# A change to a kernel

A Trainium2 kernel in Tile. Each change is traced through the code before it is run; then its result is given, and at the end why.

## The inputs

The reference program's inputs, by name, type and shape:

~~~text
L0_attn_hidden_states: float32 [8, 512, 256]
L0_attn_attention_mask: float32 [4, 256]
L0_attn_rel_embeddings: float32 [128, 256]
L0_attn_Wq: float32 [256, 256]
L0_attn_bq: float32 [256]
L0_attn_Wk: float32 [256, 256]
L0_attn_bk: float32 [256]
L0_attn_Wv: float32 [256, 256]
L0_attn_bv: float32 [256]
L0_attn_Wo: float32 [256, 256]
L0_attn_bo: float32 [256]
L0_attn_ln_scale: float32 [256]
L0_attn_ln_bias: float32 [256]
L0_ffn_W1: float32 [1024, 256]
L0_ffn_b1: float32 [1024]
L0_ffn_W2: float32 [256, 1024]
L0_ffn_b2: float32 [256]
L0_ffn_scale: float32 []
L1_attn_Wqkv: float32 [768, 256]
L1_attn_bqkv: float32 [768]
L1_attn_Wproj: float32 [256, 256]
L1_attn_bproj: float32 [256]
L1_ffn_router_weight: float32 [32, 256]
L1_ffn_router_bias: float32 [32]
L1_ffn_gate_w: float32 [32, 128, 256]
L1_ffn_up_w: float32 [32, 128, 256]
L1_ffn_down_w: float32 [32, 256, 128]
L1_ffn_shared_gate_w: float32 [256, 256]
L1_ffn_shared_up_w: float32 [256, 256]
L1_ffn_shared_down_w: float32 [256, 256]
~~~

## The kernel

This version passes the check below. Parts that the changes do not touch are left out, as marked.

~~~python
from collections import deque
from contextlib import ExitStack
from functools import partial
import numpy as np
import concourse.bass as bass
import concourse.tile as tile
from concourse import mybir
from concourse._compat import with_exitstack
from concourse.masks import make_identity
F32 = mybir.dt.float32
I32 = mybir.dt.int32
U32 = mybir.dt.uint32
# ... lines 13 to 15 left out
PSUM = bass.MemoryType.PSUM
DRAM = bass.MemoryType.DRAM
P = 128
B, S, H = 8, 512, 256
NT = S // P
NK = H // P
NH, HD = 16, 16
# ... lines 23 to 31 left out
NE = 32
TOPK = 4
# ... lines 34 to 37 left out
NS = NTOK * TOPK // P + NE
TILES = 8
ROW = 264
def _batch_norm_stats(nc, pool, tiles, eps, mhalf):
    n = len(tiles)
    mv = pool.tile([P, n, 2], F32, tag=f"mv{n}", name="mv")
    for i, t in enumerate(tiles):
# ... lines 45 to 56 left out
        self.nc, self.pattern, self.n = nc, pattern, 0
    def __call__(self, out, in_):
        on = self.pattern[self.n % len(self.pattern)]
        self.n += 1
        if on == "a":
            self.nc.scalar.copy(out, in_)
        else:
            self.nc.vector.tensor_copy(out, in_)
def _transpose_rows(nc, psum, evac, outT, tiles, ident):
    n = len(tiles)
    for k in range(NK):
        pt = psum.tile([P, S], F32, tag="misc", name="pt")
        for i, t in enumerate(tiles):
            nc.tensor.transpose(pt[:, i * P : (i + 1) * P], t[:, k * P : (k + 1) * P], ident)
        evac(outT[:, k, :], pt[:, : n * P])
def _l0_attention(nc, tc, a, x, ident, mhalf, carry, prefetch):
    with ExitStack() as ctx:
        pool = lambda name, bufs, **kw: ctx.enter_context(tc.tile_pool(name=name, bufs=bufs, **kw))
        wp = pool("a_w", 1)
        dram = pool("a_dram", 1, space=DRAM)
        ps_a = pool("a_psa", 2, space=PSUM)
        ps_s = pool("a_pss", 2, space=PSUM)
        ps_t = pool("a_pst", 2, space=PSUM)
        ps_c = pool("a_psc", 1, space=PSUM)
        ps_m = pool("a_psm", 1, space=PSUM)
        evac = _Evacuate(nc)
        wqk = carry.tile([P, 2, NK, NH, 32], F32, tag="w1", name="wqk")
        wq, wk = wqk[:, 0], wqk[:, 1]
        wv = wp.tile([P, NK, H], F32, tag="wv", name="wv")
        wo = carry.tile([P, NC, H], F32, tag="wo", name="wo")
        posw = carry.tile([P, 2, NG, W], F32, tag="w2", name="pos")
        posc, posp = posw[:, 0], posw[:, 1]
        bias = wp.tile([P, 4, NG], F32, tag="bias", name="bias")
        xns = [carry.tile([P, NT, H], F32, tag=f"xn{n}", name=f"xn{n}") for n in range(3)]
        xnT = carry.tile([P, NK, S], F32, tag="xnT0", name="xnT")
        def load(b):
            nc.sync.dma_start(x[b], a["x"][b].rearrange("(t p) c -> p t c", p=P))
        def misc(name):
            if now < 0:
                return ps_t.tile([P, S], F32, tag="pst", name=name)
            return ps_m.tile([P, S], F32, tag="misc", name=name)
        def busy(n, w):
            idle = misc("idle")
            for _ in range(n):
                nc.tensor.matmul(idle, w[:, :P], w[:, :S], start=True, stop=True)
        def turn(b, k):
            pt = misc("pt")
            for t in range(NT):
                nc.tensor.transpose(pt[:, t * P : (t + 1) * P], xns[b % 3][:, t, k * P : (k + 1) * P], ident)
            evac(xnT[:, k, :], pt)
        now = -1
        shift = [dram.tile([4 * P, 2 * W], F32, tag=f"shift{n}", name=f"shift{n}") for n in range(NSHIFT)]
        sm, rows = {}, {}
        vs = [wp.tile([P, NT, 2, NH // 2, 2 * HD], F32, tag=f"v{n}", name=f"v{n}") for n in range(2)]
        winc, cleared = [None] * (2 * NT), list(vs)
        for p in range(2):
            for i, width in ((0, S + 2 * P), (1, S + 3 * P)):
                w = wp.tile([P, 2, width], F32, tag=f"winc{i}{p}", name="winc")
                cleared.append(w)
                winc[2 * i + p], winc[2 * (NT - 1 - i) + p] = w[:, :, :S], w[:, :, width - S :]
        def values(b, t):
            pv = misc("pv")
            for k in range(NK):
                nc.tensor.matmul(
                    pv[:, :H], xnT[:, k, t * P : (t + 1) * P], wv[:, k, :], start=k == 0, stop=k == NK - 1
                )
            by_head = lambda w: w.rearrange("p (h d) -> p h d", d=HD)
            for o in range(2):
                s = slice(o * H // 2, (o + 1) * H // 2)
                nc.vector.tensor_tensor(
                    vs[b % 2][:, t, o, :, HD * o : HD * o + HD], by_head(pv[:, s]), by_head(rows["bv"][:, s]), ALU.add
                )
# ... lines 129 to 144 stand in the diff
                for m in (n, n + 1):
                    nc.scalar.activation(sm[b, g][m], pqs[n], AF.Identity, bias=bias[:, m, g : g + 1], scale=scale)
            return [partial(half, wq, 0, -SCALE), partial(half, wk, 2, 1.0)]
        first = projection(0, 0)
        with tc.tile_pool(name="a_pos", bufs=1) as pp:
            b_rows = {n: pp.tile([P, NH, 32], F32, tag=n, name=n) for n in ("bq", "bk")}
            relT = pp.tile([P, NK, P], F32, tag="relT", name="relT")
            oh = pp.tile([P, 2, W], F32, tag="oh", name="oh")
            tail = pp.tile([P, 2], F32, tag="tail", name="tail")
            nc.sync.dma_start(wk.rearrange("p k h e -> p k (h e)"), a["wk_pad"].rearrange("(k p) m -> p k m", p=P))
            nc.sync.dma_start(relT, a["relT"].rearrange("(k p) m -> p k m", p=P))
            nc.scalar.dma_start(b_rows["bk"].rearrange("p h e -> p (h e)"), a["bk_pad"].partition_broadcast(P))
            nc.sync.dma_start(wq.rearrange("p k h e -> p k (h e)"), a["wq_pad"].rearrange("(k p) m -> p k m", p=P))
            nc.scalar.dma_start(b_rows["bq"].rearrange("p h e -> p (h e)"), a["bq_pad"].partition_broadcast(P))
            nc.sync.dma_start(oh, a["onehot"].rearrange("t p w -> p t w"))
            nc.scalar.dma_start(tail, a["tail"])
            nc.sync.dma_start(wv, a["wv"].rearrange("(k p) m -> p k m", p=P))
            for name in ("bv", "bo", "ln_scale", "ln_bias"):
                rows[name] = (wp if name == "bv" else carry).tile([P, H], F32, tag=name, name=name)
            nc.sync.dma_start(rows["bv"], a["bv"].partition_broadcast(P))
            aside = wp.tile([P, 2, P], F32, tag="aside", name="aside")
            nc.sync.dma_start(aside[:, 0, :], a["later"])
            nc.sync.dma_start(aside[:, 1, :], a["earlier"])
            zeros = pp.tile([P, 8 * W], F32, tag="zeros", name="zeros")
            nc.gpsimd.memset(zeros, 0.0)
            for d in shift:
                nc.sync.dma_start(d.rearrange("(p q) w -> p (q w)", p=P), zeros)
            nc.sync.dma_start(wo, a["wo_rows"].rearrange("(g p) m -> p g m", p=P))
            for name in ("bo", "ln_scale", "ln_bias"):
                nc.sync.dma_start(rows[name], a[name].partition_broadcast(P))
            for b in range(1, 5):
                load(b)
            def normalized(pool, b):
                stats = []
                def measure(t):
                    stats.append(_batch_norm_stats(nc, pool, [x[b][:, i, :] for i in (t, t + 1)], 1e-5, mhalf))
                def norm(t):
                    for i in range(2):
                        _normalize(nc, xns[b % 3][:, t + i, :], x[b][:, t + i, :], *stats[t // 2], i)
                return [partial(f, t) for f in (measure, norm) for t in (0, 2)]
            ready = normalized(pp, 0)
            measure, norm = ready[:2], ready[2:]
            def position_keys(lhsT, out):
                ps = misc("pk_ps")
                keys = ps[:, :H].rearrange("p (h d) -> p h d", d=HD)
                for k in range(NK):
                    nc.tensor.matmul(keys, lhsT(k), wk[:, k, :, :HD], start=k == 0, stop=k == NK - 1)
                nc.vector.tensor_tensor(
                    out, keys, b_rows["bk"][:, :, :HD], ALU.add
                )
            pk = pp.tile([P, NH, 32], F32, tag="pk", name="pk")
            ends = []
            def products():
                for (w, name), e0 in (((wq, "bq"), HD), ((wk, "bk"), HD + 2)):
                    for n, f in enumerate(ends):
                        e = e0 + n
                        for part in (w[:, 0], w[:, 1], b_rows[name]):
                            prod = pp.tile([P, NH, HD], F32, tag="prod", name="prod", bufs=4)
                            nc.gpsimd.tensor_tensor(prod, part[:, :, :HD], f, ALU.mult)
                            nc.vector.tensor_reduce(
                                part[:, :, e : e + 1].rearrange("p h e -> p (h e)"), prod, AX.X, ALU.add
                            )
                            yield
            pb = ps_m.tile([P, S], F32, tag="misc", name="pb")
            def bias_columns(n, name, e):
                row = pp.tile([P, NH, 32], F32, tag=f"row{n}", name=f"row{n}")
                nc.scalar.copy(row, b_rows[name])
                nc.gpsimd.memset(row[:, :, e : e + 1], 1.0)
                for g in range(NG):
                    c = NG * n + g
                    nc.tensor.matmul(
                        pb[:, c : c + 1],
                        row[:, 4 * g : 4 * g + 4, :].rearrange("p h e -> p (h e)"),
                        ident[:, 0:1],
                        start=True,
                        stop=True,
                    )
            with tc.manual_schedule():
                nc.vector.memset(pk, 0.0)
                for w in cleared[:3]:
                    nc.vector.memset(w, 0.0)
                busy(3, zeros)
                measure[0]()
                for n, c in enumerate((P - 1, 0)):
                    f = pp.tile([P, NH, HD], F32, tag=f"end{n}", name=f"end{n}")
                    position_keys(lambda k: relT[:, k, c : c + 1].to_broadcast([P, P]), f)
                    ends.append(f)
                position_keys(lambda k: relT[:, k, :], pk[:, :, :HD])
                some = products()
                next(some)
                norm[0]()
                next(some)
                measure[1]()
                next(some)
                norm[1]()
                for g in range(NG):
                    for t, dst in ((0, posc), (1, posp)):
                        pe = ps_a.tile([P, S], F32, tag="psa", name="pe")
                        nc.tensor.matmul(
                            pe[:, :W], pk[:, 4 * g : 4 * g + 4, :].rearrange("p h e -> p (h e)"), oh[:, t, :], start=True, stop=True
                        )
                        nc.scalar.mul(dst[:, g, :], pe[:, :W], (1.0, -SCALE)[t])
                for t, dst in ((0, posc), (1, posp)):
                    nc.vector.tensor_copy(
                        dst[:, :, W - 1], tail[:, t : t + 1].to_broadcast([P, NG])
                    )
                for _ in range(3):
                    next(some)
                turn(0, 0)
                turn(0, 1)
                values(0, 0)
                values(0, 1)
                bias_columns(0, "bq", HD + 2)
                bias_columns(1, "bq", HD + 3)
                for _ in some:
# ... lines 260 to 269 stand in the diff
                for w in cleared[3:]:
                    nc.vector.memset(w, 0.0)
        sb = pool("a_sb", 2)
        ctx_ps = ps_c.tile([P, S], F32, tag="ctx", name="ctx_ps")
        def near(i):
            lo, hi = max(0, i - 1), min(NT, i + 2)
            return lo, hi, (lo - i + 1) * P, (hi - i + 1) * P
        steps = [(b, g, i, p) for b in range(B) for g in range(NG) for i in range(NT) for p in range(2)]
        wins, totals = {}, {}
        reads, adds = [], []
# ... lines 280 to 289 stand in the diff
            b, g, i, p = steps[u]
            s = sm[b, g]
            pas = [ps_a.tile([P, S], F32, tag="psa", name="pa") for j in range(2)]
            for t, (src, pos) in enumerate(((s[0], posc), (s[2], posp))):
                for pa, rs in zip(pas, heads(p)):
                    nc.tensor.matmul(
                        pa[:, t * W : (t + 1) * W], src[rs, i * P : (i + 1) * P], pos[rs, g, :], start=True, stop=True
                    )
                if t == 0 and between is not None:
                    between()
            st = sb.tile([P, 4, W], F32, tag="strip", name="strip", bufs=3)
            for j in range(2):
                nc.scalar.copy(st[:, 2 * j : 2 * j + 2, :].rearrange("p t w -> p (t w)"), pas[j])
            own = sb.tile([P, 2, 2, P], F32, tag="own", name="own", bufs=3)
            nc.gpsimd.tensor_tensor(
                own,
                aside.unsqueeze(2).to_broadcast([P, 2, 2, P]),
                st[:, :, W - 1 : W].rearrange("p (j t) o -> p t j o", t=2).to_broadcast([P, 2, 2, P]),
                ALU.mult,
            )
            d = shift[u % NSHIFT]
            nc.sync.dma_start(
                bass.AP(d.tensor, d.offset + P + 1, [[2 * W, P], [2 * W * P, 4], [1, W - 1]]), st[:, :, : W - 1]
            )
            wc = winc[u % (2 * NT)]
            wk_ = sb.tile([P, 2, WIN], F32, tag="winp", name="winp", bufs=8)
            def read():
                lo, hi, c0, c1 = near(i)
                for t, dst in ((1, wk_[:, :, c0:c1]), (0, wc[:, :, lo * P : hi * P])):
                    nc.sync.dma_start(
                        dst,
                        bass.AP(
                            d.tensor,
                            d.offset + t * 2 * W * P + P + c0,
                            [[2 * W - 1, P], [4 * W * P, 2], [1, c1 - c0]],
                        ),
                    )
            def add():
                for t, dst in ((1, wk_[:, :, P : 2 * P]), (0, wc[:, :, i * P : (i + 1) * P])):
                    nc.gpsimd.tensor_tensor(dst, dst, own[:, t], ALU.add)
            reads.append(read)
            adds.append(add)
            if len(reads) > 1:
                reads.pop(0)()
            if len(adds) > 2:
                adds.pop(0)()
            wins[u] = wc, wk_
        def products(n):
# ... lines 338 to 365 stand in the diff
            low = sb.tile([P, 1], F32, tag="low", name="low", bufs=6)
            nc.vector.tensor_tensor_reduce(e, sc, wins[n][0][:, j, :], 1.0, -LOW, ALU.add, ALU.min, low)
            r = 2 * p + j
            r = 2 * r + g % 2
            nc.scalar.activation(e, e, AF.Exp, bias=low, scale=-1.0, accum_out=totals[b, g // 2][:, i, r : r + 1])
            return e
        def turned(es):
            banks = [ps_t.tile([P, S], F32, tag="pst", name="et_ps") for _ in range(2)]
            for j, e in enumerate(es):
                for m in range(NT):
                    for f, bank in enumerate(banks):
                        rs, c = slice(64 * f, 64 * f + 64), (j * NT + m) * 64
                        nc.tensor.transpose(bank[:, c : c + 64], e[rs, m * P : (m + 1) * P], ident[rs, rs])
            et = sb.tile([P, 2, 2, NT, 64], F32, tag="et", name="et", bufs=4)
            for f, bank in enumerate(banks):
                nc.vector.tensor_copy(et[:, f].rearrange("p j m q -> p (j m q)"), bank)
            return [et[:, :, j] for j in range(2)]
        def weigh(n, ets, part):
            b, g, i, _ = steps[n]
            odd = g % 2 == 1
            for m in range(2 * part, 2 * part + 2):
                for r, et in enumerate(ets):
                    nc.tensor.matmul(
                        ctx_ps[32 * r : 32 * r + 32, i * P : (i + 1) * P],
                        vs[b % 2][:, m, g % 2, g // 2 * 4 + r, :],
                        et[:, :, m, :],
                        start=m == 0 and i == 0 and not odd,
                        stop=m == NT - 1 and odd,
                        skip_group_check=True,
                    )
            if part == 0 or i < NT - 1 or not odd:
                return
            c = carry.tile([P, S], F32, tag="cn", name="cn", bufs=2)
            nc.scalar.copy(c, ctx_ps)
            rec = sb.tile([P, NT, 8], F32, tag="rec", name="rec")
            nc.vector.reciprocal(rec, totals.pop((b, g // 2)))
            wide = sb.tile([P, NT, P], F32, tag="wide", name="wide", bufs=1)
            nc.gpsimd.tensor_copy(
                wide.rearrange("p i (r e) -> p i r e", e=HD), rec.unsqueeze(3).to_broadcast([P, NT, 8, HD])
            )
            quotients[b].append(partial(divide, b, c, wide))
        def divide(b, c, wide):
            spread = ps_m.tile([P, S], F32, tag="misc", name="spread")
            for i in range(NT):
                nc.tensor.transpose(spread[:, i * P : (i + 1) * P], wide[:, i, :], ident)
            nc.vector.tensor_tensor(c, c, spread, ALU.mult)
            cns[b].append(c)
        def finish(b):
            xn = xns[b % 3]
            stats = []
            def out(t, bank, pool):
                po = bank("po")
                for g in range(NC):
                    nc.tensor.matmul(
                        po[:, :H], cns[b][g][:, t * P : (t + 1) * P], wo[:, g, :], start=g == 0, stop=g == NC - 1
                    )
                nc.vector.tensor_tensor(xn[:, t, :], xn[:, t, :], po[:, :H], ALU.add)
                nc.gpsimd.tensor_tensor(xn[:, t, :], xn[:, t, :], rows["bo"], ALU.add)
            def measure(t, bank, pool):
                stats.append(_batch_norm_stats(nc, pool, [xn[:, i, :] for i in (t, t + 1)], 1e-7, mhalf))
            def norm(first, bank, pool):
                for t in (first, first + 1):
                    _normalize(nc, xn[:, t, :], xn[:, t, :], *stats[first // 2], t - first)
                    nc.gpsimd.tensor_tensor(xn[:, t, :], xn[:, t, :], rows["ln_scale"], ALU.mult)
                    nc.gpsimd.tensor_tensor(xn[:, t, :], xn[:, t, :], rows["ln_bias"], ALU.add)
                    nc.gpsimd.tensor_tensor(x[b][:, t, :], x[b][:, t, :], xn[:, t, :], ALU.add)
            return [*[partial(out, t) for t in range(NT)], *[partial(f, t) for f in (measure, norm) for t in (0, 2)]]
        plan, quotients = {}, {b: deque() for b in range(B)}
        def slot(steps, fs):
            for n, f in zip(steps, fs):
                plan.setdefault(n, []).append(f)
# ... lines 437 to 456 stand in the diff
                    load(3 + u)
                if u < AHEAD - 1:
                    busy(1, posc[:, 0:2].rearrange("p g w -> p (g w)"))
            es, ets = None, deque()
            for now in range(len(steps) + 3):
                n = now
                if n < len(steps):
                    b, g, i, p = steps[n]
                    if (i, p) == (0, 0):
                        if g % 2 == 0:
                            totals[b, g // 2] = sb.tile([P, NT, 8], F32, tag="totals", name="totals", bufs=2)
                    scs, parts = products(n)
                    parts.pop(0)()
                    more = parts.pop() if parts else None
                    if n + AHEAD < len(steps):
                        strips(n + AHEAD, more)
                    else:
                        if more is not None:
                            more()
# ... lines 476 to 485 stand in the diff
                    es = new
                if n % 2 and len(ets) >= 4:
                    four = [ets.popleft() for _ in range(4)]
                    weigh(n - 3, four, 0)
                elif n % 2 == 0 and n >= 4:
                    weigh(n - 4, four, 1)
                for f in plan.pop(n, ()):
                    f()
                for f in prefetch.get(n - len(steps), ()):
                    f(misc, sb)
            for n in sorted(plan):
                for f in plan[n]:
                    f()
    return rest
class _FFN:
    def __init__(self, nc, tc, a, x, ident, mhalf, carry, dram, rows):
        self.nc, self.tc, self.a, self.x, self.ident, self.mhalf = nc, tc, a, x, ident, mhalf
        self.carry, self.rows = carry, rows
        self.evac = _Evacuate(nc)
        self.b1 = carry.tile([P, NF], F32, tag="b1", name="b1")
        self.b2 = carry.tile([P, H], F32, tag="b2", name="b2")
        self.scale = carry.tile([P, 1], F32, tag="scale", name="scale")
        self.token_rows = [dram.tile([16, H], F32, tag=f"token_rows{n}", name=f"token_rows{n}") for n in range(2)]
        self.xn, self.xnT, self.stats, self.w = {}, {}, {}, {}
    def constants(self, *_):
        nc, a = self.nc, self.a
        nc.sync.dma_start(self.b1, a["b1_col"])
        nc.sync.dma_start(self.b2, a["b2"].partition_broadcast(P))
        nc.sync.dma_start(self.scale, a["lora_scale"].partition_broadcast(P))
    def load(self, *_):
        nc, a = self.nc, self.a
        self.w1 = self.carry.tile([P, NK, FF], F32, tag="w1", name="w1")
        nc.sync.dma_start(self.w1, a["w1T"].rearrange("(k p) m -> p k m", p=P))
    def load2(self, *_):
        nc, a = self.nc, self.a
        self.w2 = self.carry.tile([P, NF, H], F32, tag="w2", name="w2")
        nc.sync.dma_start(self.w2, a["w2T"].rearrange("(k p) m -> p k m", p=P))
    def prefetch(self):
        return {
            -200: [self.constants],
            -12: [self.load],
            -8: [partial(self.measure, 0)],
            -6: [partial(self.norm, 0)],
            -5: [partial(self.turn, 0, 0)],
            -4: [partial(self.turn, 0, 1)],
            -3: [self.spread_first],
            0: [self.load2],
        }
    def measure(self, b, bank, pool):
        self.stats[b] = _batch_norm_stats(
            self.nc, pool, [self.x[b][:, t, :] for t in range(NT)], 1e-5, self.mhalf
        )
    def norm(self, b, bank, pool):
        nc = self.nc
        xn = self.xn[b] = (pool if b else self.carry).tile([P, NT, H], F32, tag="xn" if b else "xn0", name="xn")
        for t in range(NT):
            _normalize(nc, xn[:, t, :], self.x[b][:, t, :], *self.stats[b], t)
            if t == 0:
                nc.sync.dma_start(self.token_rows[b % 2], xn[1:17, 0, :])
    def even_rows(self, b, half, pool, tag):
        even = pool.tile([P, 4, H], F32, tag=tag, name="even")
        rows = self.token_rows[b % 2].rearrange("(i two) c -> two i c", two=2)[0]
        self.nc.sync.dma_start(even, rows[4 * half : 4 * half + 4].partition_broadcast(P))
        return even
    def spread_first(self, *_):
        self.first = self.even_rows(0, 0, self.carry, "xn2")
    def spread(self, b, pool):
        even = [self.even_rows(b, 0, pool, "even0") if b else self.first, self.even_rows(b, 1, pool, "even1")]
        w1 = pool.tile([P, NK, FF], F32, tag="w1b", name="w1b")
        w2 = pool.tile([P, NF, H], F32, tag="w2b", name="w2b")
        self.w[b] = even, w1, w2
    def turn(self, b, k, bank, pool):
        nc = self.nc
        if k == 0:
            self.xnT[b] = (pool if b else self.carry).tile([P, NK, S], F32, tag="xnT" if b else "xnT0", name="xnT")
        xnT = self.xnT[b]
        pt = bank("pt")
        for t in range(NT):
            nc.tensor.transpose(pt[:, t * P : (t + 1) * P], self.xn[b][:, t, k * P : (k + 1) * P], self.ident)
        self.evac(xnT[:, k, :], pt)
        if k == NK - 1:
            self.odd = self.carry.tile([P, NK, 8], F32, tag="odd", name="odd", bufs=2)
            nc.vector.tensor_scalar(self.odd, xnT[:, :, 2:17:2], self.scale, None, ALU.mult)
    def fold(self, b, n):
        nc = self.nc
        even, w1, w2 = self.w[b]
        for i in range(4):
            if n < 2:
                cols = slice(i * H, (i + 1) * H)
# ... lines 575 to 587 left out
    def run(self, rest, after):
        nc, tc, x, rows = self.nc, self.tc, self.x, self.rows
        with ExitStack() as ctx:
# ... lines 591 to 597 left out
            def bank(name):
                return ps_m.tile([P, S], F32, tag="misc", name=name)
            empty = wp.tile([P, ROW], F32, tag="empty", name="empty")
            spare = wp.tile([P, NS], I32, tag="spare", name="spare")
            def hidden(b, f):
                ph = ps_h.tile([P, S], F32, tag="psh", name="ph")
                for k in range(NK):
                    nc.tensor.matmul(
                        ph, self.w[b][1][:, k, f * P : (f + 1) * P], self.xnT[b][:, k, :], start=k == 0, stop=k == NK - 1
# ... lines 607 to 615 left out
            def fill(n):
                part = slice(n * NS // B, (n + 1) * NS // B)
                to = rows.rearrange("(s p) c -> p s c", p=P)[:, part]
                filled.append(nc.sync.dma_start(to, empty.unsqueeze(1).to_broadcast([P, NS // B, ROW])))
            def number():
                with nc.allow_non_contiguous_dma(reason="a column of rows"):
                    filled.append(
# ... lines 623 to 626 left out
            with tc.manual_schedule():
# ... lines 628 to 632 left out
                for b in range(B):
                    hT = sb.tile([P, NF, S], F32, tag="hT", name="hT")
                    for f in range(NF):
# ... lines 636 to 659 left out
                        elif f in (4, 5):
                            self.turn(b + 1, f - 4, bank, sb)
# ... lines 662 to 671 left out
class _L1Inputs:
# ... lines 673 to 694 left out
    def norm(self, u):
        rstd, shift = self.stats.pop(u)
        xl = self.xl[u] = self.wp.tile([P, NT, H], F32, tag="xl", name="xl")
        for t, rows in enumerate(_halves(self.x, u)):
# ... lines 699 to 701 left out
class _Recorded:
    def __init__(self, engine):
        self.engine, self.last = engine, None
    def __getattr__(self, name):
        def call(*args, **kw):
            self.last = getattr(self.engine, name)(*args, **kw)
            return self.last
        return call
def _l1(nc, tc, a, x, out, ident, mhalf, rows, results, filled, inputs, early):
    U = B
    seen = lambda u: 4 if u % 4 < 2 else 8
    with ExitStack() as ctx:
# ... lines 714 to 716 left out
        sb = routing.enter_context(tc.tile_pool(name="m_sb", bufs=2, side="right"))
# ... lines 718 to 726 left out
        for half in range(2):
            s = slice(half * P, (half + 1) * P)
# ... lines 729 to 734 left out
            shared.append((gate, up, down))
# ... lines 736 to 744 left out
        rb, before, earlier, pages = (consts[n] for n in ("router_bias", "before", "earlier", "pages"))
# ... lines 746 to 763 left out
        def scatter(group, to, index, source, last):
            ins = nc.gpsimd.indirect_dma_start(
                to, bass.IndirectOffsetOnAxis(ap=index, axis=0), source, None, bounds_check=last
# ... lines 767 to 773 left out
            scattered[group].append(ins)
            return ins
        waiting = deque()
        def pace(free=False):
            for _ in range(min(2, len(waiting))):
                ins = waiting.popleft()()
                if not free:
                    after(ins, [vec.last])
# ... lines 782 to 793 left out
        prods, sums, sc, softs, values, turned = {}, {}, {}, {}, {}, {}
# ... lines 795 to 802 left out
        def turn1(u, c):
# ... lines 804 to 806 left out
            for t in range(NT):
                nc.tensor.transpose(pt[:, t * P : (t + 1) * P], inputs.xl[u][:, t, c * P : (c + 1) * P], ident)
            nc.scalar.copy(xlT[u][:, c, :], pt)
        def project(u, c):
            to, tag, bufs = ((q, "q", 3), (k, "k", 6))[c // NK]
            if c % NK == 0:
                to[u] = ap.tile([P, NK, S], F32, tag=tag, name=tag, bufs=bufs)
            pq = quick("pq")
            for i in range(NK):
                nc.tensor.matmul(
                    pq, inputs.wqkv[:, i, c * P : (c + 1) * P], xlT[u][:, i, :], start=i == 0, stop=i == NK - 1
                )
            nc.scalar.activation(to[u][:, c % NK, :], pq, AF.Identity, bias=inputs.bcol[:, c : c + 1])
# ... lines 820 to 843 left out
        def summed(u, g):
            ps = quick("ps")
            for c in range(NK):
                for j in range(4):
                    nc.tensor.matmul(
# ... lines 849 to 853 left out
                        skip_group_check=True,
# ... lines 855 to 857 left out
        def scored(u, g):
            if g == 0:
                sc[u] = ap.tile([P, 8, NT * NH], F32, tag="sc", name="sc")
            pt = quick("pts")
            for t in range(NT):
                nc.tensor.transpose(pt[:, t * P : (t + 1) * P], sums[u, g][:, t * P : (t + 1) * P], ident)
            nc.scalar.copy(
                sc[u][:, 4 * g : 4 * g + 4, :].rearrange("p j (t h) -> p t j h", h=NH),
                pt.rearrange("p (t j e) -> p t j e", t=NT, e=32)[:, :, :, :NH],
            )
        def softmax1(u):
            s = sc[u][:, : seen(u), :]
# ... lines 870 to 873 left out
        def softmax2(u):
            s = sc[u][:, : seen(u), :]
# ... lines 876 to 879 left out
        def weighted(u, m):
            n, r = of_row(u, m)
            values[u, m] = w = ap.tile([P, NT, H], F32, tag="value", name="value", bufs=3)
            vec.tensor_tensor(
# ... lines 884 to 886 left out
                sc[u][:, m, :].rearrange("p (r c) -> p r c", r=2).unsqueeze(3).to_broadcast([P, 2, 2 * NH, HD]),
                ALU.mult,
            )
        def gathered(u, m):
            if m == 0:
                turned[u] = [ps_o.tile([P, S], F32, tag=f"pso{c}", name=f"ao{c}") for c in range(NK)]
            w, last = values.pop((u, m)), m == seen(u) - 1
            for c, ps in enumerate(turned[u]):
                for t in range(NT):
                    nc.tensor.matmul(
                        ps[:, t * P : (t + 1) * P],
                        w[:, t, c * P : (c + 1) * P],
                        ident,
                        start=m == 0 and t == 0,
                        stop=last,
                        is_transpose=True,
                        skip_group_check=True,
                    )
            if last:
                aoT = ap.tile([P, NK, S], F32, tag="aoT", name="aoT")
                for c, ps in enumerate(turned[u]):
# ... lines 908 to 933 left out
        def norm2(u):
# ... lines 935 to 938 left out
            for t, part in enumerate(_halves(x, u)):
                nc.scalar.activation(
                    xn[u][:, t, :], part, AF.Identity, bias=shift[:, t : t + 1], scale=rstd[:, t : t + 1]
# ... lines 942 to 944 left out
        def turn2(u):
            xT[u] = (sb if u + 1 < U else keep).tile([P, NK, S], F32, tag="xT", name="xT", bufs=1)
            for c in range(NK):
                pt = quick("pt2")
                for t in range(NT):
                    nc.tensor.transpose(pt[:, t * P : (t + 1) * P], xn[u][:, t, c * P : (c + 1) * P], ident)
# ... lines 951 to 975 left out
            same = sb.tile([P, NT, 4, 4], F32, tag="same", name="same", bufs=1)
# ... lines 977 to 1016 left out
        def count(u):
# ... lines 1018 to 1020 left out
            whole = sb.tile([NE, 1], I32, tag="whole", name="whole")
            vec.tensor_scalar(whole, ps[:NE, :1], float(P - 1), None, ALU.add)
            vec.tensor_scalar(whole, whole, -P, None, ALU.bitwise_and)
            vec.tensor_copy(room[:, u + 1 : u + 2], whole)
            more = sb.tile([NE, 1], F32, tag="more", name="more")
# ... lines 1026 to 1042 left out
        def send(u):
# ... lines 1044 to 1047 left out
            for i in range(4):
                nc.tensor.matmul(by[:, i, :], tab[:, i : i + 1].to_broadcast([NE, P]), ident[:NE, :NE], start=True, stop=True)
# ... lines 1050 to 1065 left out
            slot = sb.tile([P, NT, TOPK], I32, tag="slot", name="slot")
            vec.tensor_scalar(slot, top[:, :, :TOPK], 1.0, None, ALU.subtract)
# ... lines 1068 to 1081 left out
            for t in range(NT):
                for i in range(TOPK):
                    waiting.append(
                        partial(scatter, "rows", rows, slot[:, t, i : i + 1].bitcast(U32), pay[:, t, i, :], NS * P - 1)
# ... lines 1086 to 1116 left out
        def experts():
# ... lines 1118 to 1127 left out
            for c, width in enumerate((P, NS - P)):
                nc.tensor.matmul(
                    ps[:, c * P : c * P + width],
                    index[:, c : c + 1].to_broadcast([P, P]),
                    ident[:, :width],
# ... lines 1133 to 1138 left out
        def at(time, f, *args):
            events.append((time, len(events), partial(f, *args)))
        def hop(f, *args, first, then):
            made = []
            def begin():
                made.append(f(*args))
                next(made[0])
            at(first, begin)
            at(then, lambda: next(made[0], None))
        def prepare(u, t):
            for c in range(NK):
                at(t + 0.6 * c, turn1, u, c)
            for c in range(2 * NK):
                at(t + 1.6 + 1.9 * c + (17 if c >= NK and t > 0 else 0), project, u, c)
# ... lines 1153 to 1184 left out
        def routed(u, t, n):
# ... lines 1186 to 1194 left out
            if u + 2 == U:
                late_shared.append(u)
# ... lines 1197 to 1202 left out
            hop(count, u, first=t + 23.4 + late / 2, then=t + 25.0 + late)
            if u + 2 != U:
                at(t + (30.9 if rear else 19.6 if n == 8 else 18.9), gated, u, 0)
            hop(take, u, first=t + 26.0 + late, then=t + 27.8 + late)
# ... lines 1207 to 1210 left out
            hop(send, u, first=t + 28.0 + late, then=t + 30.5 + late * 1.8)
            for r in range(2 if u + 2 != U else 0):
                hop(add_shared, u, r, first=t + 32.6 + late + r, then=t + 36.5 + late * 2 + 0.7 * r)
# ... lines 1214 to 1266 left out
        def numbers(s):
# ... lines 1268 to 1274 left out
            return dict(enumerate(found, s))
        def spread(r):
            pt = ps_r.tile([P, S], F32, tag="psr", name="ptr")
            for k in range(NK):
                nc.tensor.transpose(pt[:, k * P : (k + 1) * P], r[:, k * P : (k + 1) * P], ident)
# ... lines 1280 to 1293 left out
        def turned_hidden(hid):
            pt = ps_t.tile([P, S], F32, tag="pst", name="pth")
            nc.tensor.transpose(pt[:, :P], hid, ident)
# ... lines 1297 to 1317 left out
        def add(b, t, part):
            w = z[b, t]
            if part == 0:
                nc.vector.tensor_tensor(w[:, :2, :], w[:, :2, :], w[:, 2:, :], ALU.add)
            else:
                to = _halves(x, b)[t]
                nc.vector.tensor_tensor(to, to, w[:, part - 1, :], ALU.add)
# ... lines 1325 to 1332 left out
        def finish(b, s):
            sent = scattered["results"][-16:]
            for t in range(NT):
                beside.setdefault(s + 3 + 3 * t, []).append(partial(gather, b, t, sent))
                for part in range(3):
                    beside.setdefault(s + 8 + 3 * t + part, []).append(partial(add, b, t, part))
            for r in range(2):
                beside.setdefault(s + 22 + r, []).append(partial(put, b, (r,)))
        with tc.manual_schedule():
            tiles, which, rTs, made, hidTs = {}, {}, {}, {}, {}
            weights = lambda s: store[:, bass.ds(which[s], 1), :].rearrange("p e c -> p (e c)")
            for s in range(TILES):
                tiles[s] = fetch(s)
            for s in range(-3, NS):
# ... lines 1347 to 1350 left out
                if 0 <= s + 2 < NS:
                    if (s + 2) % 8 == 0:
                        which.update(numbers(s + 2))
                    made[s + 2] = expert_hidden(weights(s + 2), rTs.pop(s + 2))
# ... lines 1355 to 1358 left out
                result(weights(s), tiles.pop(s), hidTs.pop(s))
# ... lines 1360 to 1369 left out
            for t in range(NT):
                for part in range(3):
                    add(B - 1, t, part)
                put(B - 1, t)
@with_exitstack
def decoder_kernel(ctx: ExitStack, tc: tile.TileContext, a: dict, out: bass.AP):
    nc = tc.nc
    keep = ctx.enter_context(tc.tile_pool(name="keep", bufs=1))
    x = []
    for b in range(B):
        x.append(keep.tile([P, NT, H], F32, tag=f"x{b}", name=f"x{b}"))
    nc.scalar.dma_start(x[0], a["x"][0].rearrange("(t p) c -> p t c", p=P))
    ident = keep.tile([P, P], F32, tag="ident", name="ident")
    make_identity(nc, ident)
# ... lines 1384 to 1388 left out
    with ExitStack() as carried:
        carry = carried.enter_context(tc.tile_pool(name="carry", bufs=1))
        ffn = _FFN(nc, tc, a, x, ident, mhalf, carry, dram, rows)
        rest = _l0_attention(nc, tc, a, x, ident, mhalf, carry, ffn.prefetch())
        with tc.tile_pool(name="early", bufs=1, side="right") as early:
# ... lines 1394 to 1396 left out
            _l1(nc, tc, a, x, out, ident, mhalf, rows, results, filled, inputs, early)
# ... lines 1398 to 1402 left out
def _constants():
    onehot = np.zeros((2, P, W), np.float32)
    j = np.arange(W - 1)
    for t, r in enumerate((127 - j, j - 127)):
# ... lines 1407 to 1417 left out
    tiles = np.arange(NB).reshape(B // 2, 2, 2, 2).transpose(2, 0, 1, 3).reshape(NB)
    before = (i[None, :] < i[:, None]).astype(np.float32).reshape(16)
# ... lines 1420 to 1438 left out
def _experts(gate, up, down):
    first = np.concatenate([gate, up], axis=1).transpose(0, 2, 1).reshape(NE, NK, P, H).transpose(0, 2, 1, 3)
    return np.concatenate([first.reshape(NE, P, NK * H), down.transpose(0, 2, 1)], axis=2)
# ... lines 1442 to 1486 left out
~~~

## The check

Each version is built for the chip and then run in the instruction-level simulator with its race detector on. The run must end, and the outputs must be finite and agree with the reference within bounds. A version can fail by a data race, a semaphore race, a deadlock, NaN or inf, wrong values, a read of memory that it has not written, or a refusal by the build. The simulator fills memory that was never written with NaN and refuses most reads of bytes that still belong to an earlier tile. Tile gives a tile its slot at its first write; tiles of one tag take their slots in the order in which the code first writes them, while other ready work may be reordered; a deadlock over slots is found when the kernel is built. The race detector takes semaphore waits and drains, with what follows from them, as order. Queue order serves between TensorE's matmuls and transposes, except in the row-tile case below; on another engine it does not order a compute instruction's write after an earlier compute instruction's read, whatever the distance. It also counts as data races, when nothing orders them, two engines on one PSUM bank and 32-partition quadrant, reads included; two matmuls from different row tiles of one tiling mode into one bank and quadrant; and two Pool instructions in which different Q7 cores both read or both write the same 16 partitions, the cores being counted from each operand's start partition. A wait on an engine's compute instruction covers its earlier compute instructions. Most reads of SBUF or PSUM bytes last written under another tensor's name are refused, padding included.

## Change 1, to the kernel above

~~~diff
--- before.py
+++ after.py
@@ -129,16 +129,16 @@
         def projection(b, g):
             pqs = {}
             def half(w, n, scale, part):
-                if part == 0:
-                    pq = pqs[n] = misc("pq")
-                    for k in range(NK):
-                        nc.tensor.matmul(
-                            pq,
-                            w[:, k, 4 * g : 4 * g + 4, :].rearrange("p h e -> p (h e)"),
-                            xnT[:, k, :],
-                            start=k == 0,
-                            stop=k == NK - 1,
-                        )
+                if part < NK:
+                    if part == 0:
+                        pqs[n] = misc("pq")
+                    nc.tensor.matmul(
+                        pqs[n],
+                        w[:, part, 4 * g : 4 * g + 4, :].rearrange("p h e -> p (h e)"),
+                        xnT[:, part, :],
+                        start=part == 0,
+                        stop=part == NK - 1,
+                    )
                     return
                 if n == 0:
                     sm[b, g] = [sb.tile([P, S], F32, tag=f"sm{m}", name=f"sm{m}") for m in range(4)]
@@ -260,10 +260,12 @@
                     pass
                 values(0, 2)
                 values(0, 3)
-                first[0](0)
+                for k in range(NK):
+                    first[0](k)
                 bias_columns(2, "bk", HD)
                 bias_columns(3, "bk", HD + 1)
-                first[1](0)
+                for k in range(NK):
+                    first[1](k)
                 flat = bias.rearrange("p n g -> p (n g)")
                 nc.vector.tensor_scalar(flat[:, : 2 * NG], pb[:, : 2 * NG], -SCALE, None, ALU.mult)
                 nc.vector.tensor_copy(flat[:, 2 * NG :], pb[:, 2 * NG : 4 * NG])
@@ -280,10 +282,10 @@
         cns = {b: [] for b in range(B)}
         rest = []
         def project(b, g):
-            def whole(f):
-                f(0)
-                f(1)
-            return [partial(whole, f) for f in projection(b, g)]
+            def last(f):
+                f(NK - 1)
+                f(NK)
+            return [part for f in projection(b, g) for part in (partial(f, 0), partial(last, f))]
         def heads(p):
             return [slice(32 * r, 32 * r + 32) for r in (2 * p, 2 * p + 1)]
         def strips(u, between=None):
@@ -338,28 +340,32 @@
             b, g, i, p = steps[n]
             s = sm[b, g]
             scs = [ps_s.tile([P, S], F32, tag="pss", name="sc") for j in range(2)]
+            near_keys(n, scs, 0)
             cut = i * P
             def part(side_, c0, c1):
                 for sc, rs in zip(scs, heads(p)):
                     nc.tensor.matmul(
-                        sc[:, c0:c1], s[side_][rs, cut : cut + P], s[2 + side_][rs, c0:c1], start=c0 == 0, stop=False,
+                        sc[:, c0:c1], s[side_][rs, cut : cut + P], s[2 + side_][rs, c0:c1], start=False, stop=False,
                         skip_group_check=True,
                     )
             parts = [partial(part, side_, c0, c1) for side_, c0, c1 in ((0, 0, cut), (1, cut, S)) if c0 < c1]
             return scs, parts
-        def near_keys(n, j, sc):
+        def near_keys(n, scs, turn_):
             i = steps[n][2]
             lo, hi, c0, c1 = near(i)
             for m in range(lo, hi):
-                nc.tensor.matmul(
-                    sc[:, m * P : (m + 1) * P],
-                    wins[n + 2 * (m - i)][1][:, j, (i - m + 1) * P : (i - m + 2) * P],
-                    ident,
-                    start=False,
-                    stop=m == hi - 1,
-                    is_transpose=True,
-                    skip_group_check=True,
-                )
+                for j, sc in enumerate(scs):
+                    f = (j + turn_) % 2
+                    rs = slice(64 * f, 64 * f + 64)
+                    nc.tensor.matmul(
+                        sc[:, m * P + 64 * f : m * P + 64 * f + 64],
+                        wins[n + 2 * (m - i)][1][rs, j, (i - m + 1) * P : (i - m + 2) * P],
+                        ident[rs, rs],
+                        start=turn_ == 0 and m == lo,
+                        stop=turn_ == 1 and m == hi - 1,
+                        is_transpose=True,
+                        skip_group_check=True,
+                    )
         def weights(n, j, sc):
             b, g, i, p = steps[n]
             e = sb.tile([P, S], F32, tag="e", name="e", bufs=4)
@@ -437,20 +443,20 @@
         for b in range(B):
             n = 8 * NG * b
             for g in range(1, NG):
-                slot((n + 8 * g - 8, n + 8 * g - 7), project(b, g))
+                slot([max(n + 8 * g - 9 + m, 0) for m in range(4)], project(b, g))
             slot((n + 21, n + 35), [lambda b=b: quotients[b].popleft()()] * 2)
             done = finish(b)
             if b + 1 == B:
                 rest.extend(done)
                 continue
-            slot((n + 36, n + 37, n + 38, n + 39, n + 40, n + 41, n + 48, n + 49), [partial(f, misc, sb) for f in done])
-            slot((n + 24, n + 25), project(b + 1, 0))
-            slot(range(n + 26, n + 30), [partial(values, b + 1, t) for t in range(NT)])
-            slot((n + 20, n + 22), [partial(turn, b + 1, k) for k in range(NK)])
+            slot((n + 36, n + 37, n + 38, n + 43, n + 40, n + 47, n + 48, n + 49), [partial(f, misc, sb) for f in done])
+            slot(range(n + 23, n + 27), project(b + 1, 0))
+            slot(range(n + 27, n + 31), [partial(values, b + 1, t) for t in range(NT)])
+            slot((n + 19, n + 20), [partial(turn, b + 1, k) for k in range(NK)])
             slot((n - 8, n - 7, n, n + 1) if b else (0, 1, 8, 9), normalized(sb, b + 1))
         with tc.manual_schedule():
             for f in first:
-                f(1)
+                f(NK)
             for u in range(AHEAD):
                 strips(u)
                 if u >= 2:
@@ -476,10 +482,9 @@
                         for todo in (reads, adds):
                             if todo:
                                 todo.pop(0)()
-                    new = []
-                    for j in range(2):
-                        near_keys(n, j, scs[j])
-                        new.append(weights(n, j, scs[j]))
+                    nc.tensor.drain()
+                    near_keys(n, scs, 1)
+                    new = [weights(n, j, sc) for j, sc in enumerate(scs)]
                 if n <= len(steps):
                     if es:
                         ets.extend(turned(es))
~~~

### Trace

1. The hunks, in order.
- `half`: one K matmul per call for `part < NK` (NK = 256/128 = 2); `pqs[n] = misc("pq")` at part 0; activations into `sm0..sm3` at part 2.
- Prologue: `first[0](k)`, `first[1](k)` for k = 0, 1.
- `project`: four callables, `f(0)` and `last(f)` for wq, then for wk.
- `products`: `near_keys(n, scs, 0)` runs first on both `pss` banks; the `part` matmuls get `start=False`.
- `near_keys`: 64-partition transposes, `rs` = 0:64 or 64:128, 64 output columns, reading `winp`.
- Plan slots move for `project`, `finish`, `values` and `turn`; `f(NK)` for `first`.
- Main loop: `nc.tensor.drain()`, `near_keys(n, scs, 1)`, then `weights`.

2. Prologue. `now` is -1, so `misc` gives `pst` (2 slots). The two pq tiles take both, each with k = 0 start and k = 1 stop. `f(NK)` reads them before `busy` needs a `pst` slot. The sequence is the same matmuls as before.

3. Value of NG. `NG` is left out. Heads are taken as `4 * g : 4 * g + 4` of NH = 16, so NG = 4 and n = 32b. `steps` has 256 entries, index 32b + 8g + 2i + p.

4. The single `misc` slot. `ps_m` has bufs 1, and pq now stays open across a step boundary. Does another `misc` tile get its first write in between? Slots for b = 0:
- g = 1: max(-1..2, 0) gives 0, 0, 1, 2. For b > 0 the slots are n-1, n, n+1, n+2.
- g = 2: n+7 to n+10. g = 3: n+15 to n+18.
- turn: n+19, n+20. divide: n+21.
- project(b+1, 0): n+23 to n+26. values: n+27 to n+30.
- Next batch's g = 1: n+31 to n+34. divide at n+35.
- `out` t = 0, 1, 2 at n+36, n+37, n+38; `out` t = 3 at n+43. The next batch's g = 2 holds n+39 to n+42, and g = 3 starts at n+47.

Each open pq spans two consecutive steps, and no other `misc` user sits inside a pair. `measure` and `norm` take the bank argument but do not call it. No slot cycle forms in the plan.

5. FFN prefetch. `turn` at -5 and -4 lands on steps 251 and 252. For b = 7 (n = 224) the last pq closes at 242, and no project(b+1) exists. The bank is free by then.

6. `finish` order. The list is out0..3, measure0, measure2, norm0, norm2. measure0 at n+40 reads t = 0, 1, written at n+36 and n+37. measure2 at n+47 reads t = 2, 3, and out3 ran at n+43. `stats` is appended in the order 0, 2, so norm0 (n+48) and norm2 (n+49) index it correctly.

7. `xnT` overwrite. `turn(b+1, 0)` at n+19 follows the last read of batch b's `xnT` at n+18. project(b+1, 0) at n+23 follows both turns. `normalized(b+1)` ends at n+1, or at step 9 for b = 0. Every reader sees the right batch.

8. `sm` availability. `strips(n + AHEAD)` needs `sm[b, g][0]` and `[2]`. `AHEAD` is left out. The prologue's `load(3 + u)` for u ≥ 2 must reach batch 7 and no further, which gives AHEAD = 5. Group 8g is stripped at step 8g-5, and the last activation is at 8g-9+3 = 8g-6, one step earlier. For `sm` bufs 2, group g's first write at 8g-8 needs group g-2's tiles released; their last read is at step 8g-9. The slot is free in time.

9. `winp` reads in turn 0. These now come before `strips(n + AHEAD)` of the same step. Step n reads `wins[n+2]` for m = i+1. Has window n+2 been loaded and added to? `strips(u)` issues read(u-1) and add(u-2). By step n-1, `strips(n+4)` has issued read(n+3) and add(n+2). At n = 0 the prologue's `strips(4)` issued add(2). At the tail, step 250 runs `strips(255)` (add 253); the `todo` loop gives add 254 at step 251 and add 255 at step 252. Step 252 needs window 254 and step 253 needs 255, both added one step earlier. The columns read, `(i - m + 1) * P` onward, lie in c0:c1 of window m.

10. Written bits in `sc`. Turn 0, m = lo: j = 0 writes columns lo·128..+64 and j = 1 writes lo·128+64..+128, each with start. The input is [64, 128], so the output covers all 128 partitions. The Trainium skill, "PSUM — Partial Sum Buffer", states that first_mm clears the bits of the whole bank on the written quadrants, and that an fp32 transpose sets bits on its own columns.
- For i = 1 (lo 0, hi 3), bank 0 then has bits on 0:64, 128:192 and 256:320.
- `part` with `start=False` adds on those columns and overwrites the rest; together the parts cover 0:512.
- Turn 1 adds the other halves.

Output column q of half f is partition 64f+q of the window, the same mapping as the full transpose. The sums equal the old ones.

11. Row tiles inside `near_keys`. In turn 0, bank 0 receives only rows 0:64 and bank 1 only rows 64:128; turn 1 swaps them. So one bank gets both 64-row tiles, in all quadrants. The Trainium skill's PSUM page requires software synchronisation between different row tiles on one bank. `nc.tensor.drain()` stands between turn 0 and turn 1, and the check counts drains as order. It is traced inside `manual_schedule`, after the `part` and `strips` matmuls. This pair is closed by the drain.

12. The `part` matmuls against turn 0. For p = 0, bank 1 takes rows 64:128 from the 64-row transpose, then rows 32:64 from `part`, with no drain between them. Is that a conflict? The check names different row tiles of one tiling mode, and these are 64-row and 32-row modes. Within the 32-row mode each bank sees a single `rs`. `part` and turn 1 are separated by the drain. Whether queue order fully covers the mixed-mode pair on the same columns rests on that mode clause alone.

13. Across steps. `pss` has 2 slots and 2 tiles per step. Turn 0 of step n+1 writes rows 0:64 into the bank that took rows 64:128 in turn 1 of step n. The new tile waits for release, which follows the vector read in `weights`, which waited on turn 1's matmuls. That semaphore chain orders them.

14. Neighbours and legality. The drain waits only on earlier TensorE work, whose inputs were issued earlier, so it adds no cycle. `ident[rs, rs]` and the window start at the same partition, 0 or 64. The output starts at partition 0 and lies within one bank. No new tiles are allocated.

15. Weighing. No certain fault was found in slots, order or values. The riskiest new access is turn 1's write of the opposite 64-row tile into each `sc` bank, closed by `nc.tensor.drain()`. Next is the mixed-mode pair of step 12, a possible race. The forecast is a pass.

Verdict before the run: it passes the check (chance of passing: 66 in 100).

### Result

The version passed the check.

## Why change 1 passed

A near version failed with a data race:

~~~text
PsumBankConflict: PSUM bank conflict (core 0): PE WRITE(sc_455) and the earlier PE WRITE(sc_455) both use PSUM bank 2, partitions 0-31, and nothing orders them: the earlier instruction is PE instruction #86 and engine PE is only synchronized with PE instructions through #77. PSUM collision: two Tensor Engine matmuls from different row tiles (stationary operands at SBUF partitions 0 and 64, tiling mode 64x128) write the same PSUM bank quadrant (partitions 0-127 and 0-127) without ordering. The PE array runs different row tiles of one tiling mode concurrently; on trn2 this is NRT error 1004 (PSUM_COLLISION) at 4 or more fp32 columns per matmul and silently wrong sums at 1-2 columns.
[cut]
~~~

From that version to this one (the hunks that bear on the fault; 5 others are left out):

~~~diff
--- before.py
+++ after.py
@@ -339,30 +341,30 @@
             s = sm[b, g]
             scs = [ps_s.tile([P, S], F32, tag="pss", name="sc") for j in range(2)]
+            near_keys(n, scs, 0)
             cut = i * P
             def part(side_, c0, c1):
                 for sc, rs in zip(scs, heads(p)):
                     nc.tensor.matmul(
-                        sc[:, c0:c1], s[side_][rs, cut : cut + P], s[2 + side_][rs, c0:c1], start=c0 == 0, stop=False,
+                        sc[:, c0:c1], s[side_][rs, cut : cut + P], s[2 + side_][rs, c0:c1], start=False, stop=False,
                         skip_group_check=True,
                     )
             parts = [partial(part, side_, c0, c1) for side_, c0, c1 in ((0, 0, cut), (1, cut, S)) if c0 < c1]
             return scs, parts
-        def near_keys(n, scs):
+        def near_keys(n, scs, turn_):
             i = steps[n][2]
             lo, hi, c0, c1 = near(i)
-            for turn_ in range(2):
-                for m in range(lo, hi):
-                    for j, sc in enumerate(scs):
-                        f = (j + turn_) % 2
-                        rs = slice(64 * f, 64 * f + 64)
-                        nc.tensor.matmul(
-                            sc[:, m * P + 64 * f : m * P + 64 * f + 64],
-                            wins[n + 2 * (m - i)][1][rs, j, (i - m + 1) * P : (i - m + 2) * P],
-                            ident[rs, rs],
-                            start=False,
-                            stop=turn_ == 1 and m == hi - 1,
-                            is_transpose=True,
-                            skip_group_check=True,
-                        )
+            for m in range(lo, hi):
+                for j, sc in enumerate(scs):
+                    f = (j + turn_) % 2
+                    rs = slice(64 * f, 64 * f + 64)
+                    nc.tensor.matmul(
+                        sc[:, m * P + 64 * f : m * P + 64 * f + 64],
+                        wins[n + 2 * (m - i)][1][rs, j, (i - m + 1) * P : (i - m + 2) * P],
+                        ident[rs, rs],
+                        start=turn_ == 0 and m == lo,
+                        stop=turn_ == 1 and m == hi - 1,
+                        is_transpose=True,
+                        skip_group_check=True,
+                    )
         def weights(n, j, sc):
             b, g, i, p = steps[n]
@@ -481,8 +483,7 @@
                             if todo:
                                 todo.pop(0)()
-                    new = []
-                    near_keys(n, scs)
-                    for j in range(2):
-                        new.append(weights(n, j, scs[j]))
+                    nc.tensor.drain()
+                    near_keys(n, scs, 1)
+                    new = [weights(n, j, sc) for j, sc in enumerate(scs)]
                 if n <= len(steps):
                     if es:
~~~

The weakest place is `near_keys`. With `f = (j + turn_) % 2`, each `sc` bank is written by rows 0:64 in one turn and by rows 64:128 in the other, on all 128 output partitions. The rule comes from the message, and the Trainium skill, "PSUM — Partial Sum Buffer", agrees with it: different row tiles of one tiling mode run concurrently, so queue order does not keep their writes to one bank and quadrant apart.

The near version issued both turns back to back under `for turn_ in range(2):`. Its message names `sc_455` twice, stationary operands at partitions 0 and 64, and mode 64x128. `near_keys` is the only printed 64-row writer of `sc`, and within one turn a bank gets only one start partition, so the pair is a turn-0 and a turn-1 transpose into one bank.

The same transposes stand in this version. `near_keys(n, scs, 0)` now runs in `products`, and `nc.tensor.drain()` precedes `near_keys(n, scs, 1)`; the check counts a drain as order. Moving turn 0 without the drain was not run.

Turn 0 now writes first, so it carries the clear, `start=turn_ == 0 and m == lo`, and `part` has `start=False`: it adds where turn 0 wrote and overwrites elsewhere.

The 32-row `part` matmuls follow turn 0 into the same bank without a drain. The check exempts that mixed-mode pair; the pass settles nothing about it on the chip.

The trace in hindsight. Step 11 decided it: both 64-row tiles reach each `sc` bank, and `nc.tensor.drain()` separates them. One statement in step 4 is false: "Each open pq spans two consecutive steps". For b = 0, g = 1 the slots are 0, 0, 1, 2, so the wq tile opens and closes within step 0; the conclusion is unaffected. Steps 3 and 8 inferred NG = 4 and AHEAD = 5 from their uses because the definitions are left out, and steps 4, 5 and 7 to 9 rest on those values. The result settles step 12's doubt for the check: the 64-row and 32-row pair raised no race. For the chip that doubt stays open.

To carry over. When a 128-row matmul or transpose is split into 64-row tiles, list for each PSUM bank and quadrant which start partitions write it, and find a drain or semaphore wait between any two different row tiles of the same tiling mode that write it. When the first writer of the bank changes, check that `start` moved with it.
